# A change to a kernel

A Trainium2 kernel in Tile. Each change is traced through the code before it is run; then its result is given, and at the end why.

## The inputs

From the reference program:

~~~python
kernel_name = 'mk_decoder_preln_d1_seqx_r4_0e5453'
~~~

The reference program's inputs, by name, type and shape:

~~~text
x: float32 [8, 512, 256]
ctx_1024: float32 [8, 512, 256]
L0_attn_W_A: float32 [16, 256]
L0_attn_W_V: float32 [256, 256]
L0_attn_W_O: float32 [256, 256]
L0_attn_b_O: float32 [256]
L0_xattn_WK: float32 [256, 256]
L0_xattn_WV: float32 [256, 256]
L0_xattn_WQ: float32 [256, 256]
L0_ffn_router_w: float32 [256, 16]
L0_ffn_wg_r: float32 [16, 256, 64]
L0_ffn_wu_r: float32 [16, 256, 64]
L0_ffn_wd_r: float32 [16, 64, 256]
L0_ffn_wg_s: float32 [2, 256, 128]
L0_ffn_wu_s: float32 [2, 256, 128]
L0_ffn_wd_s: float32 [2, 128, 256]
~~~

## The kernel

This version passes the check below.

~~~python
from contextlib import ExitStack, nullcontext
import concourse.bass as bass
import concourse.tile as tile
from concourse import mybir
from concourse._compat import with_exitstack
from concourse.masks import make_causal_mask, make_identity
F32 = mybir.dt.float32
I32 = mybir.dt.int32
AF = mybir.ActivationFunctionType
ALU = mybir.AluOpType
AX = mybir.AxisListType
PSUM = bass.MemoryType.PSUM
DRAM = bass.MemoryType.DRAM
P = 128
B, S, D = 8, 512, 256
NT = S // P
KC = D // P
H, HD = 16, 16
NE = 16
MR = 64
NRT = NE * MR // P
NMT = NRT + 2
NSH = 2
GROUPS = ((0, 1, 2, 3, 4, 5), (6, 7))
XW = D + 2
FAR = float(1 << 16)
QT = 4
def n_tiles(g):
    n = (len(GROUPS[g]) * S * 2 + NE * (P - 1)) // P
    return -(-n // QT) * QT
EPS = 1e-5
ZW = P + S
HPT = 4
MASKED = -1e30
def merged(*lists):
    at = [((i + 0.5) / len(x), n, i) for n, x in enumerate(lists) for i in range(len(x))]
    return [lists[n][i] for _, n, i in sorted(at)]
def idle(n):
    return [lambda: None] * n
@with_exitstack
def decoder_layer(ctx: ExitStack, tc: tile.TileContext, x, ctxT, waT, wvT, woT, bo, wkT, xwv, wqT, wr, wg, wu, wd, out):
    nc = tc.nc
    const = ctx.enter_context(tc.tile_pool(name="const", bufs=1))
    sb = ctx.enter_context(tc.tile_pool(name="sb", bufs=2))
    small = ctx.enter_context(tc.tile_pool(name="small", bufs=4))
    dram = ctx.enter_context(tc.tile_pool(name="dram", bufs=2, space=DRAM))
    ps = ctx.enter_context(tc.tile_pool(name="ps", bufs=2, space=PSUM))
    st = [dict() for _ in range(B)]
    def load_x(b):
        st[b]["x"] = sb.tile([P, NT, D], F32, tag="x", bufs=4, name=f"x{b}")
        nc.sync.dma_start(out=st[b]["x"], in_=x[b].rearrange("(c p) d -> p c d", p=P))
    def load_ctx(b):
        st[b]["ctxT"] = sb.tile([P, KC, S], F32, tag="ctxT", bufs=1, name=f"ctxT{b}")
        nc.sync.dma_start(out=st[b]["ctxT"], in_=ctxT[b])
    load_x(0)
    ident = const.tile([P, P], F32, name="ident")
    make_identity(nc, ident)
    mask = const.tile([P, P], F32, name="mask")
    make_causal_mask(nc, mask, MASKED)
    power = const.tile([P, NT], F32, name="power")
    nc.gpsimd.memset(power, -0.5)
    rank_i = sb.tile([P, NT, NE], I32, tag="h", bufs=3, name="rank_i")
    nc.gpsimd.iota(rank_i, pattern=[[0, NT], [-1, NE]], base=NE, channel_multiplier=0)
    rank = const.tile([P, NT, NE], F32, name="rank")
    nc.vector.tensor_copy(rank, rank_i)
    ones = const.tile([P, P], F32, name="ones")
    nc.gpsimd.memset(ones, 1.0)
    before = const.tile([P, P], F32, name="before")
    nc.gpsimd.affine_select(out=before, in_=ones, compare_op=ALU.is_gt, fill=0.0, base=0, pattern=[[1, P]], channel_multiplier=-1)
    def counted(name, shape, pattern, channel):
        i = sb.tile(shape, I32, tag="h", bufs=3, name=f"{name}_i")
        nc.gpsimd.iota(i, pattern=pattern, base=0, channel_multiplier=channel)
        f = const.tile(shape, F32, name=name)
        nc.vector.tensor_copy(f, i)
        return f
    tok = counted("tok", [P, max(len(g) for g in GROUPS) * NT], [[S, max(len(g) for g in GROUPS)], [1, NT]], NT)
    expert_no = counted("expert_no", [P, NE], [[1, NE]], 0)
    def load(name, src, shape, tag=None):
        t = sb.tile(shape, F32, tag=tag, name=name) if tag else const.tile(shape, F32, name=name)
        nc.sync.dma_start(out=t, in_=src)
        return t
    wa_sb = load("wa_sb", waT, [P, KC, H])
    wv_sb = load("wv_sb", wvT, [P, KC, D])
    wq_sb = load("wq_sb", wqT, [P, KC, D], "qT")
    wk_sb = load("wk_sb", wkT, [P, KC, D], "v2")
    load_ctx(0)
    xwv_sb = load("xwv_sb", xwv, [P, KC, D])
    load_x(1)
    wo_sb = load("wo_sb", woT, [P, KC, D])
    bo_sb = load("bo_sb", bo.partition_broadcast(P), [P, 1, D])
    wr_sb = load("wr_sb", wr, [P, KC, NE])
    wg_sb = load("wg_sb", wg[:, :, NRT * P:], [P, KC, NSH * P])
    wu_sb = load("wu_sb", wu[:, :, NRT * P:], [P, KC, NSH * P])
    wd_sb = load("wd_sb", wd[:, NRT:, :], [P, NSH, D])
    wgu_r = const.tile([P, 2, KC, NE * MR], F32, name="wgu_r")
    wdn_d = dram.tile([NE * MR, D], F32, tag="wdn_d", bufs=1, name="wdn_d")
    def load_experts():
        last = st[0]["T_ins"]
        for n, w in enumerate((wg, wu)):
            with tc.issue_after(last):
                last = nc.sync.dma_start(out=wgu_r[:, n], in_=w[:, :, :NE * MR]).ins
        for o in range(2):
            with tc.issue_after(last):
                last = nc.sync.dma_start(out=wdn_d.rearrange("(t o m) d -> o t m d", o=2, m=MR)[o], in_=wd[o * MR:(o + 1) * MR, :NRT, :].rearrange("m t d -> t m d")).ins
    blank = dram.tile([P, XW], F32, tag="blank", bufs=1, name="blank")
    def load_blank():
        t = sb.tile([P, XW], F32, tag="pr", bufs=2, name="blank_sb")
        nc.gpsimd.memset(t, 0.0)
        nc.gpsimd.memset(t[:, 0:1], FAR)
        nc.sync.dma_start(out=blank, in_=t)
    def put_blanks(g, e, behind):
        xg, n, m = grp[g]["xg"], grp[g]["n"], NE // 4 + (e == 3)
        with tc.issue_after(behind):
            ins = nc.sync.dma_start(
                out=bass.AP(xg.tensor, xg.offset + e * (NE // 4) * (n + P) * XW, [[(n + P) * XW, m], [XW, P], [1, XW]]),
                in_=bass.AP(blank.tensor, blank.offset, [[0, m], [XW, P], [1, XW]]),
            ).ins
        tc.declare_no_dep(ins, group=f"send{g}", reason="rows of different places")
        tc.add_to_no_dep_group(f"send{g}", ins)
    grp = []
    for g, bs in enumerate(GROUPS):
        n = len(bs) * S
        first = const.tile([P, NE], F32, name=f"first{g}")
        nc.vector.tensor_scalar(first, expert_no, float(n + P), float(P), ALU.mult, ALU.add)
        xg = dram.tile([NE * (n + P) + P, XW], F32, tag=f"xg{g}", bufs=1, name=f"xg{g}")
        grp.append({
            "g": g, "n": n, "first": first, "xg": xg,
            "yg": dram.tile([2 * n, D], F32, tag=f"yg{g}", bufs=1, name=f"yg{g}"),
        })
    nc.vector.tensor_scalar_mul(wa_sb, wa_sb, HD ** -0.5)
    qk_sb = const.tile([P, KC, D], F32, name="qk_sb")
    def make_qk():
        for m in range(KC):
            pq = ps.tile([P, 512], F32, tag="mm", bufs=3, name=f"pqk{m}")
            for k in range(KC):
                nc.tensor.matmul(pq[:, :D], wq_sb[:, k, m * P:(m + 1) * P], wk_sb[:, k, :], start=(k == 0), stop=(k == KC - 1))
            nc.scalar.mul(qk_sb[:, m, :], pq[:, :D], D ** -0.5)
    v_bufs = [const.tile([P, NT // 2, H, 2 * HD], F32, name=f"vh{i}") for i in range(2)]
    half_i = sb.tile([P, 3], I32, tag="h", bufs=3, name="half_i")
    nc.gpsimd.iota(half_i, pattern=[[0, 3]], base=0, channel_multiplier=1)
    for i in range(2):
        nc.vector.tensor_single_scalar(half_i[:, i:i + 1], half_i[:, 2:3], 4 + i, ALU.logical_shift_right)
    half = const.tile([P, 3], F32, name="half")
    nc.vector.tensor_copy(half, half_i)
    own = half[:, 2:3]
    odd, even = half[:, 0:1], half[:, 1:2]
    nc.vector.scalar_tensor_tensor(odd, half[:, 1:2], -2.0, half[:, 0:1], ALU.mult, ALU.add)
    nc.vector.tensor_scalar(even, odd, -1.0, 1.0, ALU.mult, ALU.add)
    def measured(src, c, stats):
        nc.vector.bn_stats(stats["bn"][:, c, :], src[:, c, :])
        nc.vector.bn_aggr(stats["mv"][:, c, :], stats["bn"][:, c, :])
    def new_stats(b, n):
        return {
            "bn": small.tile([P, NT, 6], F32, tag="bn", name=f"bn{n}_{b}"),
            "mv": small.tile([P, NT, 2], F32, tag="mv", name=f"mv{n}_{b}"),
            "rs": small.tile([P, NT], F32, tag="rs", name=f"rs{n}_{b}"),
        }
    def normed(b, src, stats, n, cs, into=None):
        lo, hi = cs[0], cs[-1] + 1
        ve = small.tile([P, NT], F32, tag="ve", name=f"ve{n}_{b}_{lo}")
        nc.vector.tensor_scalar_add(ve[:, lo:hi], stats["mv"][:, lo:hi, 1], EPS)
        nc.gpsimd.tensor_tensor(stats["rs"][:, lo:hi], ve[:, lo:hi], power[:, lo:hi], ALU.pow)
        got = []
        for c in cs:
            xn = into[:, c, -D:] if into is not None else sb.tile([P, D], F32, tag="xn", bufs=2, name=f"xn{n}_{b}_{c}")
            nc.vector.tensor_scalar(
                xn, src[:, c, :], stats["mv"][:, c, 0:1], stats["rs"][:, c:c + 1], ALU.subtract, ALU.mult
            )
            got.append(xn)
        return got
    def transposed(b, xns, dst, n, cs):
        w = len(cs) * P
        for k in range(KC):
            pt = ps.tile([P, 512], F32, tag="tr", bufs=2, name=f"pt{n}_{b}_{cs[0]}_{k}")
            for i, xn in enumerate(xns):
                nc.tensor.transpose(pt[:, i * P:(i + 1) * P], xn[:, k * P:(k + 1) * P], ident)
            to = dst[:, k, cs[0] * P:cs[0] * P + w]
            if k == 0:
                nc.scalar.copy(to, pt[:, :w])
            else:
                nc.vector.tensor_copy(to, pt[:, :w])
    def ln1(b, cs):
        def f():
            s = st[b]
            if cs[0] == 0:
                s["st1"] = new_stats(b, 1)
                s["xn1"] = sb.tile([P, NT, D], F32, tag="xn1", bufs=1, name=f"xn1_{b}")
            for c in cs:
                measured(s["x"], c, s["st1"])
            normed(b, s["x"], s["st1"], 1, cs, s["xn1"])
        return f
    def steps_front(b):
        s = st[b]
        steps = []
        def tr1(cs):
            def f():
                if cs[0] == 0:
                    s["xnT"] = sb.tile([P, KC, S], F32, tag="xT", bufs=4, name=f"xnT{b}")
                transposed(b, [s["xn1"][:, c, :] for c in cs], s["xnT"], 1, cs)
            return f
        steps += [tr1([0, 1]), tr1([2, 3])]
        def zsoft():
            pz = ps.tile([P, 512], F32, tag="mm", bufs=3, name=f"pz{b}")
            for k in range(KC):
                nc.tensor.matmul(pz[:H, :], wa_sb[:, k, :], s["xnT"][:, k, :], start=(k == 0), stop=(k == KC - 1))
            nm = small.tile([H, 1], F32, tag="znm", name=f"znm{b}")
            nc.vector.tensor_reduce(nm, pz[:H, :], AX.X, ALU.max, negate=True)
            zp = sb.tile([H, ZW], F32, tag="pr", bufs=2, name=f"zp{b}")
            nc.gpsimd.memset(zp[:, :P], 0.0)
            zs = small.tile([H, 1], F32, tag="zs", name=f"zs{b}")
            nc.scalar.activation(zp[:, P:], pz[:H, :], AF.Exp, bias=nm, accum_out=zs)
            zr = small.tile([H, 1], F32, tag="zr", name=f"zr{b}")
            nc.vector.reciprocal(zr, zs)
            nc.vector.tensor_scalar_mul(zp[:, P:], zp[:, P:], zr)
            zd = dram.tile([H, ZW], F32, tag="zd", name=f"zd{b}")
            nc.sync.dma_start(out=zd, in_=zp)
            s["T"] = []
            for q in range(H // HPT):
                t = sb.tile([P, HPT, S], F32, tag="T", bufs=4, name=f"T{b}_{q}")
                src = bass.AP(zd.tensor, zd.offset + q * HPT * ZW + 1, [[1, P], [ZW, HPT], [1, S]])
                s["T_ins"] = nc.sync.dma_start(out=t, in_=src).ins
                s["T"].append(t)
            if 2 <= b < 6:
                for g in range(2):
                    put_blanks(g, b - 2, s["T_ins"])
        steps.append(zsoft)
        def values(jp):
            def f():
                vh = v_bufs[b % 2]
                pv = ps.tile([P, 2, D], F32, tag="mm", bufs=3, name=f"pv{b}_{jp}")
                xr = sb.tile([P, KC, 2, P], F32, tag="h", bufs=3, name=f"xr{b}_{jp}")
                pair = s["xnT"][:, :, 2 * jp * P:2 * (jp + 1) * P]
                nc.scalar.copy(xr, pair.rearrange("p k (i t) -> p k i t", t=P)[:, :, :, ::-1])
                for i in range(2):
                    for k in range(KC):
                        nc.tensor.matmul(pv[:, i, :], xr[:, k, i, :], wv_sb[:, k, :], start=(k == 0), stop=(k == KC - 1))
                for o in range(2):
                    dst = vh[:, jp, o::2, :].rearrange("p h (i d) -> p h i d", d=HD)
                    src = pv.rearrange("p i (h o d) -> p h o i d", o=2, d=HD)[:, :, o]
                    if o == 0:
                        nc.scalar.copy(dst, src)
                    else:
                        nc.vector.tensor_copy(dst, src[:, :, ::-1, :])
            return f
        steps += [values(0), values(1)]
        def queries(m):
            def f():
                if m == 0:
                    s["qT"] = sb.tile([P, KC, S], F32, tag="qT", name=f"qT{b}")
                pq = ps.tile([P, 512], F32, tag="mm", bufs=3, name=f"pq{b}_{m}")
                for k in range(KC):
                    nc.tensor.matmul(pq, qk_sb[:, k, m * P:(m + 1) * P], s["ctxT"][:, k, :], start=(k == 0), stop=(k == KC - 1))
                nc.scalar.copy(s["qT"][:, m, :], pq)
            return f
        def context_values(jp):
            def f():
                if jp == 0:
                    s["v2"] = sb.tile([P, NT, D], F32, tag="v2", name=f"v2_{b}")
                pv = ps.tile([P, 2, D], F32, tag="mm", bufs=3, name=f"pv2_{b}_{jp}")
                for i in range(2):
                    j = 2 * jp + i
                    for k in range(KC):
                        nc.tensor.matmul(pv[:, i, :], s["ctxT"][:, k, j * P:(j + 1) * P], xwv_sb[:, k, :], start=(k == 0), stop=(k == KC - 1))
                nc.scalar.copy(s["v2"][:, 2 * jp:2 * jp + 2, :], pv)
                if jp == 1 and b + 1 < B:
                    load_ctx(b + 1)
            return f
        def bias():
            nc.gpsimd.tensor_tensor(s["x"], s["x"], bo_sb.to_broadcast([P, NT, D]), ALU.add)
        if b == 0:
            steps.append(make_qk)
        steps += [queries(0), queries(1), context_values(0), context_values(1), bias]
        return steps
    def loaded(G, last, engine, ap, most):
        with tc.issue_after(G[last]) if last in G else nullcontext():
            return nc.values_load_multi_w_load_instructions(
                ap, [engine], min_val=0, max_val=most, skip_runtime_bounds_check_because="one-hot sums of constants and counts of rows, bounded by them")[1]
    def steps_back(b):
        s = st[b]
        steps = []
        def conv(hh, jp):
            def f():
                if hh == 0 and jp == 0:
                    s["oT"] = sb.tile([P, KC, S], F32, tag="oT", bufs=1, name=f"oT{b}")
                if jp == 0:
                    s["pc"] = [ps.tile([P, 512], F32, tag="mm", bufs=3, name=f"pc{b}_{hh}_{o}") for o in range(2)]
                for o in range(2):
                    for g in range(4):
                        h = 8 * hh + 2 * g + o
                        nc.tensor.matmul(
                            s["pc"][o][32 * g:32 * g + 32, 2 * jp * P:],
                            v_bufs[b % 2][:, jp, h, :],
                            s["T"][h // HPT][:, h % HPT, :S - 2 * jp * P],
                            start=(jp == 0),
                            stop=(jp == NT // 2 - 1),
                        )
            return f
        def summed(hh):
            def f():
                (pe, po), to = s["pc"], s["oT"][:, hh, :]
                late, moved = (sb.tile([P, S - P], F32, tag="h", bufs=3, name=f"late{b}_{hh}_{i}") for i in range(2))
                nc.scalar.mul(to, pe, even)
                nc.scalar.mul(late, po[:, :S - P], even)
                nc.vector.scalar_tensor_tensor(late, pe[:, :S - P], odd, late, ALU.mult, ALU.add)
                nc.vector.scalar_tensor_tensor(to, po, odd, to, ALU.mult, ALU.add)
                nc.vector.stream_shuffle(moved, late, [*range(HD, 2 * HD), *range(HD)])
                nc.vector.tensor_tensor(to[:, P:], to[:, P:], moved, ALU.add)
            return f
        for hh in range(2):
            steps += [conv(hh, 0), conv(hh, 1), summed(hh)]
        def proj(cp):
            def f():
                if cp == 0:
                    s["st2"] = new_stats(b, 2)
                    s["kT"] = sb.tile([P, KC, S], F32, tag="xT", bufs=4, name=f"kT{b}")
                po = ps.tile([P, 2, D], F32, tag="mm", bufs=3, name=f"po{b}_{cp}")
                for i in range(2):
                    c = 2 * cp + i
                    for k in range(KC):
                        nc.tensor.matmul(po[:, i, :], s["oT"][:, k, c * P:(c + 1) * P], wo_sb[:, k, :], start=(k == 0), stop=(k == KC - 1))
                xs = s["x"][:, 2 * cp:2 * cp + 2, :]
                nc.vector.tensor_tensor(xs, po, xs, ALU.add)
                for c in (2 * cp, 2 * cp + 1):
                    measured(s["x"], c, s["st2"])
                s["xn2", cp] = normed(b, s["x"], s["st2"], 2, [2 * cp, 2 * cp + 1])
            return f
        def tr2(cp):
            def f():
                transposed(b, s["xn2", cp], s["kT"], 2, [2 * cp, 2 * cp + 1])
            return f
        def scores(i):
            def f():
                w = (i + 1) * P
                pc = ps.tile([P, 512], F32, tag="mm", bufs=3, name=f"psc{b}_{i}")
                for k in range(KC):
                    nc.tensor.matmul(pc[:, :w], s["qT"][:, k, i * P:w], s["kT"][:, k, :w], start=(k == 0), stop=(k == KC - 1))
                nc.vector.tensor_tensor(pc[:, w - P:w], pc[:, w - P:w], mask, ALU.add)
                nm = small.tile([P, 1], F32, tag="nm", name=f"nm{b}_{i}")
                nc.vector.tensor_reduce(nm, pc[:, :w], AX.X, ALU.max, negate=True)
                pr = sb.tile([P, ZW], F32, tag="pr", bufs=2, name=f"pr{b}_{i}")
                sm = small.tile([P, 1], F32, tag="sm", name=f"sm{b}_{i}")
                nc.scalar.activation(pr[:, :w], pc[:, :w], AF.Exp, bias=nm, accum_out=sm)
                ri = small.tile([P, 1], F32, tag="ri", name=f"ri{b}_{i}")
                nc.vector.reciprocal(ri, sm)
                s["pr", i], s["ri", i] = pr, ri
            return f
        def probsT(i):
            def f():
                w = (i + 1) * P
                pt = ps.tile([P, 512], F32, tag="tr", bufs=2, name=f"ppt{b}_{i}")
                for j in range(i + 1):
                    nc.tensor.transpose(pt[:, j * P:(j + 1) * P], s["pr", i][:, j * P:(j + 1) * P], ident)
                s["pT", i] = sb.tile([P, S], F32, tag="pT", name=f"pT{b}_{i}")
                if i % 2 == 0:
                    nc.vector.tensor_copy(s["pT", i][:, :w], pt[:, :w])
                else:
                    nc.scalar.copy(s["pT", i][:, :w], pt[:, :w])
            return f
        def attend(i):
            def f():
                pa = ps.tile([P, 512], F32, tag="mm", bufs=3, name=f"pa{b}_{i}")
                for j in range(i + 1):
                    nc.tensor.matmul(pa[:, :D], s["pT", i][:, j * P:(j + 1) * P], s["v2"][:, j, :], start=(j == 0), stop=(j == i))
                xs = s["x"][:, i, :]
                nc.vector.scalar_tensor_tensor(xs, pa[:, :D], s["ri", i], xs, ALU.mult, ALU.add)
                if i == 0:
                    s["st3"] = new_stats(b, 3)
                    s["row"] = [sb.tile([P, NT, XW], F32, tag="row", bufs=2, name=f"row{b}_{r}") for r in range(2)]
                    s["x2T"] = sb.tile([P, KC, S], F32, tag="xT", bufs=4, name=f"x2T{b}")
                measured(s["x"], i, s["st3"])
                if i % 2 == 1:
                    s["xn3", i // 2] = normed(b, s["x"], s["st3"], 3, [i - 1, i], s["row"][0])
                    nc.gpsimd.tensor_copy(s["row"][1][:, i - 1:i + 1, 2:], s["row"][0][:, i - 1:i + 1, 2:])
            return f
        def tr3(cp):
            def f():
                transposed(b, s["xn3", cp], s["x2T"], 3, [2 * cp, 2 * cp + 1])
            return f
        steps += [proj(0), proj(1), tr2(0), scores(0), scores(1), tr2(1), probsT(0), scores(2), probsT(1), attend(0), scores(3),
                  attend(1), probsT(2), attend(2), probsT(3), tr3(0), attend(3), tr3(1)]
        def router():
            pl = ps.tile([P, 512], F32, tag="mm", bufs=3, name=f"pl{b}")
            pl3 = pl[:, :NT * NE].rearrange("p (c e) -> p c e", e=NE)
            for c in range(NT):
                for k in range(KC):
                    nc.tensor.matmul(pl3[:, c, :], s["x2T"][:, k, c * P:(c + 1) * P], wr_sb[:, k, :], start=(k == 0), stop=(k == KC - 1))
            n = [0]
            def new(shape):
                n[0] += 1
                return small.tile(shape, F32, tag=f"r{n[0]}", bufs=1, name=f"r{n[0]}_{b}")
            def wide(t):
                return t.unsqueeze(2).to_broadcast([P, NT, NE])
            tt, red = nc.vector.tensor_tensor, nc.vector.tensor_reduce
            lm, sh, e, su, rc, pb = new([P, NT]), new([P, NT, NE]), new([P, NT, NE]), new([P, NT]), new([P, NT]), new([P, NT, NE])
            red(lm, pl3, AX.X, ALU.max)
            tt(sh, pl3, wide(lm), ALU.subtract)
            nc.scalar.activation(e, sh, AF.Exp)
            red(su, e, AX.X, ALU.add)
            nc.vector.reciprocal(rc, su)
            tt(pb, e, wide(rc), ALU.mult)
            one, top = [], []
            left = pb
            for r in range(2):
                mx, eq, fi, oh = new([P, NT]), new([P, NT, NE]), new([P, NT]), new([P, NT, NE])
                red(mx, left, AX.X, ALU.max)
                tt(eq, left, wide(mx), ALU.is_equal)
                tt(eq, eq, rank, ALU.mult)
                red(fi, eq, AX.X, ALU.max)
                tt(oh, eq, wide(fi), ALU.is_equal)
                one.append(oh)
                top.append(mx)
                if r == 0:
                    left = new([P, NT, NE])
                    nc.vector.scalar_tensor_tensor(left, oh, -2.0, pb, ALU.mult, ALU.add)
            ts = new([P, NT])
            tt(ts, top[0], top[1], ALU.add)
            nc.vector.tensor_scalar_add(ts, ts, 1e-9)
            tr = new([P, NT])
            nc.vector.reciprocal(tr, ts)
            for r in range(2):
                tt(s["row"][r][:, :, 1], top[r], tr, ALU.mult)
            s["oh"] = one
        def ranked():
            g, bi = where[b]
            G = grp[g]
            tt, red = nc.vector.tensor_tensor, nc.vector.tensor_reduce
            both = small.tile([P, NT, NE], F32, tag="both", bufs=1, name=f"both{b}")
            tt(both, s["oh"][0], s["oh"][1], ALU.add)
            pk = ps.tile([P, 2, NT, NE], F32, tag="mm", bufs=3, name=f"pk{b}")
            nc.tensor.matmul(pk[:, 0], before, both, start=True, stop=True)
            nc.tensor.matmul(pk[:, 1], ones, both, start=True, stop=True)
            run = small.tile([P, NT + 1, NE], F32, tag="run", bufs=2, name=f"run{b}")
            nc.vector.tensor_copy(run[:, 0], G["first"] if bi == 0 else G["run"][:, NT])
            for c in range(NT):
                tt(run[:, c + 1], run[:, c], pk[:, 1, c], ALU.add)
            G["run"] = run
            at = small.tile([P, NT, NE], F32, tag="at", bufs=1, name=f"at{b}")
            tt(at, pk[:, 0], run[:, :NT], ALU.add)
            place = small.tile([P, 2, NT], I32, tag="place", bufs=2, name=f"place{b}")
            for r in range(2):
                hit = small.tile([P, NT, NE], F32, tag="hit", bufs=2, name=f"hit{b}_{r}")
                tt(hit, s["oh"][r], at, ALU.mult)
                spot = small.tile([P, NT], F32, tag="spot", bufs=2, name=f"spot{b}_{r}")
                red(spot, hit, AX.X, ALU.add)
                nc.vector.tensor_copy(place[:, r], spot)
                nc.vector.tensor_scalar_add(s["row"][r][:, :, 0], tok[:, bi * NT:(bi + 1) * NT], float(r * G["n"]))
            s["place"] = place
        def send(r):
            def f():
                g, bi = where[b]
                for c in range(NT):
                    ins = nc.gpsimd.indirect_dma_start(
                        out=grp[g]["xg"][:, :],
                        out_offset=bass.IndirectOffsetOnAxis(ap=s["place"][:, r, c:c + 1], axis=0),
                        in_=s["row"][r][:, c, :],
                        in_offset=None,
                    ).ins
                    if (bi, c, r) != (0, 0, 0):
                        tc.declare_no_dep(ins, group=f"send{g}", reason="rows of different places")
                    tc.add_to_no_dep_group(f"send{g}", ins)
            return f
        steps += [router, ranked, send(0), send(1)]
        return steps
    def steps_shared(b):
        s = st[b]
        steps = []
        def hidden(mt):
            def f():
                pg = ps.tile([P, 512], F32, tag="gu", bufs=3, name=f"pg{b}_{mt}")
                pu = ps.tile([P, 512], F32, tag="gu", bufs=3, name=f"pu{b}_{mt}")
                for w, p in ((wg_sb, pg), (wu_sb, pu)):
                    for k in range(KC):
                        nc.tensor.matmul(p, w[:, k, mt * P:(mt + 1) * P], s["x2T"][:, k, :], start=(k == 0), stop=(k == KC - 1))
                h = sb.tile([P, S], F32, tag="h", bufs=3, name=f"h{b}_{mt}")
                nc.scalar.activation(h, pg, AF.Tanh, scale=0.5)
                nc.vector.scalar_tensor_tensor(h, h, 1.0, pg, ALU.add, ALU.mult)
                nc.vector.scalar_tensor_tensor(h, h, 0.5, pu, ALU.mult, ALU.mult)
                s["h", mt] = h
            return f
        steps += [hidden(mt) for mt in range(NSH)]
        def down(cp):
            def f():
                pd = ps.tile([P, 2, D], F32, tag="gu", bufs=3, name=f"pd{b}_{cp}")
                for i in range(2):
                    c = 2 * cp + i
                    for mt in range(NSH):
                        nc.tensor.matmul(pd[:, i, :], s["h", mt][:, c * P:(c + 1) * P], wd_sb[:, mt, :], start=(mt == 0), stop=(mt == NSH - 1))
                xs = s["x"][:, 2 * cp:2 * cp + 2, :]
                nc.vector.tensor_tensor(xs, pd, xs, ALU.add)
                if cp == 1 and b in GROUPS[0]:
                    s["kept"] = dram.tile([P, NT, D], F32, tag="kept", bufs=B, name=f"kept{b}")
                    nc.sync.dma_start(out=s["kept"], in_=s["x"])
            return f
        steps += [down(cp) for cp in range(2)]
        return steps
    def tiled(g):
        G = grp[g]
        T = n_tiles(g)
        tt = nc.vector.tensor_tensor
        def new(n, shape=(P, NE), dt=F32):
            return small.tile(list(shape), dt, tag=n, bufs=1, name=f"{n}_{g}")
        def per_tile(n, of, dt=F32):
            w, out = new("held"), new(n, (P, 1), dt)
            tt(w, here, of, ALU.mult)
            nc.vector.tensor_reduce(out, w, AX.X, ALU.add)
            return out
        n = new("count")
        tt(n, G["run"][:, NT], G["first"], ALU.subtract)
        whole = new("whole", dt=I32)
        nc.vector.tensor_scalar_add(whole, n, float(P - 1))
        nc.vector.tensor_single_scalar(whole, whole, 7, ALU.logical_shift_right)
        tl = new("tl")
        nc.vector.tensor_copy(tl, whole)
        end = new("end")
        nc.vector.tensor_tensor_scan(end, ones[:, :NE], tl, 0.0, ALU.mult, ALU.add)
        begin = new("begin")
        tt(begin, end, tl, ALU.subtract)
        here = new("here")
        nc.vector.tensor_scalar(here, begin, own, None, ALU.is_le)
        nc.vector.scalar_tensor_tensor(here, end, own, here, ALU.is_gt, ALU.mult)
        past = new("past")
        nc.vector.tensor_scalar(past, begin, own, -float(P), ALU.subtract, ALU.mult)
        ex = per_tile("ex", expert_no)
        row = new("row")
        tt(row, past, G["first"], ALU.add)
        fit = new("fit")
        nc.vector.scalar_tensor_tensor(fit, G["run"][:, NT], -float(P), row, ALU.add, ALU.min)
        last = new("last", (P, 1))
        nc.vector.tensor_reduce(last, here, AX.X, ALU.add)
        nc.vector.tensor_scalar(last, last, -float(NE * (G["n"] + P)), float(NE * (G["n"] + P)), ALU.mult, ALU.add)
        row0 = per_tile("row0", fit)
        tt(row0, row0, last, ALU.add)
        G["table"] = row0, ex
        tt(row, row, fit, ALU.subtract)
        G["had"] = per_tile("had", row)
    def tabled(g):
        G = grp[g]
        T = n_tiles(g)
        pt = ps.tile([P, 512], F32, tag="tr", bufs=2, name=f"ptab{g}")
        for i, a in enumerate(G["table"]):
            nc.tensor.transpose(pt[:1, i * P:(i + 1) * P], a, ident)
        G["row0"] = const.tile([1, T], I32, name=f"row0_{g}")
        nc.vector.tensor_copy(G["row0"], pt[:1, :T])
        had = small.tile([P, T], F32, tag="hit", bufs=2, name=f"had_of{g}")
        nc.vector.tensor_scalar_mul(had, ident[:, :T], G["had"])
        nc.tensor.matmul(pt[:, 2 * P:2 * P + T], ones, had, start=True, stop=True)
        G["far"] = const.tile([P, T], F32, name=f"far{g}")
        nc.vector.tensor_scalar(G["far"], pt[:, 2 * P:2 * P + T], own, FAR, ALU.is_gt, ALU.mult)
        G["col"] = const.tile([1, T], I32, name=f"col{g}")
        nc.vector.tensor_scalar_mul(G["col"], pt[:1, P:P + T], float(MR))
    def steps_routed(g):
        G = grp[g]
        steps = []
        def fetch(q):
            def f():
                xs = sb.tile([P, QT, XW], F32, tag="T" if g else "xs", bufs=4 if g else 3, name=f"xs{g}_{q}")
                r0s = loaded(G, "sp", mybir.EngineType.SP, G["row0"][:, q * QT:(q + 1) * QT], NE * (G["n"] + P))
                for i, r0 in enumerate(r0s):
                    G["sp"] = nc.sync.dma_start(out=xs[:, i, :], in_=G["xg"][bass.ds(r0, P), :]).ins
                G["xs", q] = xs
            return f
        def pick(q):
            def f():
                wgu = sb.tile([P, QT, 2, KC, MR], F32, tag="wgu", bufs=2, name=f"wgu{g}_{q}")
                es = loaded(G, "act", mybir.EngineType.Activation, G["col"][:, q * QT:(q + 1) * QT], (NE - 1) * MR)
                for i, e in enumerate(es):
                    G["act"] = nc.scalar.copy(wgu[:, i], wgu_r[:, :, :, bass.ds(e, MR)]).ins
                wdn = sb.tile([P, QT // 2, D], F32, tag="wdn", bufs=3, name=f"wdn{g}_{q}")
                for eng, name, engine, i0, cols in (
                    (nc.scalar, "act", None, 2, es[2:]),
                    (nc.sync, "sp", mybir.EngineType.SP, 0, G["col"][:, q * QT:q * QT + 2]),
                ):
                    if engine is not None:
                        cols = loaded(G, name, engine, cols, (NE - 1) * MR)
                    for i, e in enumerate(cols):
                        G[name] = eng.dma_start(out=wdn[i * MR:(i + 1) * MR, i0 // 2, :], in_=wdn_d[bass.ds(e, MR), :]).ins
                G["wgu", q], G["wdn", q] = wgu, wdn
            return f
        def turn(q):
            def f():
                xs = G["xs", q]
                G["to", q] = small.tile([P, QT], I32, tag="to", bufs=3, name=f"to{g}_{q}")
                nc.vector.tensor_tensor(G["to", q], xs[:, :, 0], G["far"][:, q * QT:(q + 1) * QT], ALU.max)
                xT = sb.tile([P, KC, QT, P], F32, tag="xsT", name=f"xsT{g}_{q}")
                for k in range(KC):
                    pt = ps.tile([P, 512], F32, tag="tr", bufs=2, name=f"pxt{g}_{q}_{k}")
                    for i in range(QT):
                        nc.tensor.transpose(pt[:, i * P:(i + 1) * P], xs[:, i, 2 + k * P:2 + (k + 1) * P], ident)
                    to = xT[:, k].rearrange("p i t -> p (i t)")
                    if k == 0:
                        nc.scalar.copy(to, pt)
                    else:
                        nc.vector.tensor_copy(to, pt)
                G["xT", q] = xT
            return f
        def hidden(q):
            def f():
                wgu, xT = G["wgu", q], G["xT", q]
                p = ps.tile([P, 2, QT // 2, P], F32, tag="gu", bufs=3, name=f"pgu{g}_{q}")
                for n in range(2):
                    for j in range(QT // 2):
                        for k in range(KC):
                            for o in range(2):
                                i = 2 * j + o
                                nc.tensor.matmul(p[o * MR:(o + 1) * MR, n, j, :], wgu[:, i, n, k, :], xT[:, k, i, :], start=(k == 0), stop=(k == KC - 1))
                h = sb.tile([P, QT // 2, P], F32, tag="rh", bufs=2, name=f"rh{g}_{q}")
                nc.scalar.activation(h, p[:, 0], AF.Tanh, scale=0.5)
                nc.vector.scalar_tensor_tensor(h, h, 1.0, p[:, 0], ALU.add, ALU.mult)
                nc.vector.scalar_tensor_tensor(h, h, 0.5, p[:, 1], ALU.mult, ALU.mult)
                G["h", q] = h
            return f
        def down(q):
            def f():
                h, wdn = G["h", q], G["wdn", q]
                py = [ps.tile([P, QT // 2, D], F32, tag="gu", bufs=3, name=f"py{g}_{q}_{o}") for o in range(2)]
                for j in range(QT // 2):
                    for o in range(2):
                        nc.tensor.matmul(py[o][:, j, :], h[o * MR:(o + 1) * MR, j, :], wdn[o * MR:(o + 1) * MR, j, :], start=True, stop=True)
                if g == 0:
                    y = [sb.tile([P, D], F32, tag="y", bufs=5, name=f"y{g}_{q}_{i}") for i in range(QT)]
                else:
                    y = sb.tile([P, QT, D], F32, tag="xT", bufs=4, name=f"y{g}_{q}")
                    y = [y[:, i, :] for i in range(QT)]
                for o in range(2):
                    for j in range(QT // 2):
                        i = 2 * j + o
                        w = G["xs", q][:, i, 1:2]
                        if j == 0:
                            nc.scalar.mul(y[i], py[o][:, j, :], w)
                        else:
                            nc.vector.tensor_scalar_mul(y[i], py[o][:, j, :], w)
                        ins = nc.gpsimd.indirect_dma_start(
                            out=G["yg"][:, :],
                            out_offset=bass.IndirectOffsetOnAxis(ap=G["to", q][:, i:i + 1], axis=0),
                            in_=y[i],
                            in_offset=None,
                            bounds_check=2 * G["n"] - 1,
                            oob_is_err=False,
                        ).ins
                        if (q, o, j) != (0, 0, 0):
                            tc.declare_no_dep(ins, group=f"take{g}", reason="rows of different tokens")
                        tc.add_to_no_dep_group(f"take{g}", ins)
            return f
        nq = n_tiles(g) // QT
        steps += [lambda: tiled(g), lambda: tabled(g), fetch(0), fetch(1), pick(0), fetch(2)]
        if g:
            steps.append(fetch(3))
        steps.append(turn(0))
        for q in range(nq + 1):
            if q + 1 < nq:
                steps += [pick(q + 1), turn(q + 1)]
            if q < nq:
                steps.append(hidden(q))
            if q + 3 + g < nq:
                steps.append(fetch(q + 3 + g))
            if q > 0:
                steps.append(down(q - 1))
        return steps
    def steps_join(g):
        G = grp[g]
        steps = []
        def keep(bi):
            def f():
                b = GROUPS[g][bi]
                x = sb.tile([P, NT, D], F32, tag=("oT", "xn1", "ctxT")[bi % 3], bufs=1, name=f"xj{b}")
                nc.sync.dma_start(out=x, in_=st[b]["kept"])
                G["xj", bi] = x
            return f
        def take(bi):
            def f():
                y = [sb.tile([P, NT, D], F32, tag=tag, name=f"yj{GROUPS[g][bi]}_{tag}") for tag in ("qT", "v2")]
                for r in range(2):
                    rows = r * G["n"] + bi * S
                    nc.sync.dma_start(out=y[r], in_=G["yg"][rows:rows + S, :].rearrange("(p c) d -> p c d", c=NT))
                G["yj", bi] = y
            return f
        def join(bi):
            def f():
                b = GROUPS[g][bi]
                x, y = G["xj", bi] if g == 0 else st[b]["x"], G["yj", bi]
                for r in range(2):
                    nc.vector.tensor_tensor(x, x, y[r], ALU.add)
                nc.sync.dma_start(out=out[b].rearrange("(c p) d -> p c d", p=P), in_=x)
            return f
        n = len(GROUPS[g])
        return [keep(bi) for bi in range(n) if g == 0], [take(bi) for bi in range(n)], [join(bi) for bi in range(n)]
    where = {b: (g, i) for g, bs in enumerate(GROUPS) for i, b in enumerate(bs)}
    early, late = steps_routed(0), steps_routed(1)
    dispatch, early = [early[0], *idle(4), *early[1:6], *idle(12)], early[6:]
    first_late = GROUPS[1][0]
    early = [early[:16], early[16:48], early[48:]]
    ln = [[ln1(b, [0, 1]), ln1(b, [2, 3])] for b in range(B)]
    for f in [*ln[0], *steps_front(0), *ln[1]]:
        f()
    for b in range(B):
        if b + 2 < B:
            load_x(b + 2)
        now = [steps_back(b)]
        if b > 0:
            now.append(steps_shared(b - 1))
        if b + 1 < B:
            now.append(steps_front(b + 1) + (ln[b + 2] if b + 2 < B else []))
        if b >= first_late:
            now.append([*(dispatch if b == first_late else []), *early[b - first_late]])
        if b == B - 1:
            router, ranked, *send = now[0][-4:]
            hidden, down = now[1][:NSH], now[1][NSH:]
            now[:2] = now[0][:-4], hidden
        for f in merged(*now):
            f()
        if b == 0:
            load_blank()
        if b == 1:
            load_experts()
    hidden, rest = (lambda x: (x[:NSH], x[NSH:]))(steps_shared(B - 1))
    gap = early[-1]
    q = len(gap) // 4
    for f in [router, *down, *gap[:q], ranked, hidden[0], send[0], *gap[q:2 * q], send[1], *gap[2 * q:3 * q], late[0], hidden[1], late[1],
              *late[2:6], *gap[3 * q:], *rest]:
        f()
    keeps, takes, joins = steps_join(0)
    n = len(keeps)
    old = [keeps[0], takes[0], keeps[1], takes[1]]
    for i in range(n):
        old.append(joins[i])
        if i + 2 < n:
            old += [keeps[i + 2], takes[i + 2]]
    keeps, takes, joins = steps_join(1)
    for f in merged(late[6:], old):
        f()
    for f in [*keeps, *takes, *joins]:
        f()
_OUTS = [((B, S, D), "float32")]
def _laid_out(i):
    import numpy as np
    def rows(a):
        return a.reshape(-1, P, a.shape[-1]).transpose(1, 0, 2)
    def experts(r, s):
        return rows(np.concatenate([r.transpose(1, 0, 2).reshape(D, -1), s.transpose(1, 0, 2).reshape(D, -1)], axis=1))
    ctxT = i["ctx_1024"].reshape(B, S, KC, P).transpose(0, 3, 2, 1)
    return {
        "x": i["x"],
        "ctxT": ctxT,
        "waT": rows(i["L0_attn_W_A"].T),
        "wvT": rows(i["L0_attn_W_V"].T),
        "woT": rows(i["L0_attn_W_O"].T),
        "bo": i["L0_attn_b_O"].reshape(1, D),
        "wkT": rows(i["L0_xattn_WK"].T),
        "xwv": rows(i["L0_xattn_WV"]),
        "wqT": rows(i["L0_xattn_WQ"].T),
        "wr": rows(i["L0_ffn_router_w"]),
        "wg": experts(i["L0_ffn_wg_r"], i["L0_ffn_wg_s"]),
        "wu": experts(i["L0_ffn_wu_r"], i["L0_ffn_wu_s"]),
        "wd": rows(np.concatenate([i["L0_ffn_wd_r"].reshape(-1, D), i["L0_ffn_wd_s"].reshape(-1, D)], axis=0)),
    }
def kernel(**inputs):
    import numpy as _np
    import concourse.bacc as _bacc
    import concourse.tile as _tile
    from concourse import mybir as _mybir
    from concourse.bass_utils import run_bass_kernel_spmd as _run
    nc = _bacc.Bacc("TRN2", target_bir_lowering=False, num_devices=1)
    arrays, args = {}, []
    for name, a in _laid_out({k: _np.asarray(v) for k, v in inputs.items()}).items():
        a = _np.ascontiguousarray(a)
        arrays[f"in_{name}_dram"] = a
        args.append(nc.dram_tensor(f"in_{name}_dram", a.shape, _mybir.dt.from_np(a.dtype), kind="ExternalInput").ap())
    for i, (shape, dtype) in enumerate(_OUTS):
        dt = _mybir.dt.from_np(_np.dtype(dtype))
        args.append(nc.dram_tensor(f"out_{i}_dram", shape, dt, kind="ExternalOutput").ap())
    with _tile.TileContext(nc) as tc:
        decoder_layer(tc, *args)
    r = _run(nc, [arrays], core_ids=[0])
    return r.results[0]["out_0_dram"]
~~~

## The check

Each version is built for the chip and then run in the instruction-level simulator with its race detector on. The run must end, and the outputs must be finite and agree with the reference within bounds. A version can fail by a data race, a semaphore race, a deadlock, NaN or inf, wrong values, a read of memory that it has not written, or a refusal by the build. The simulator fills memory that was never written with NaN and refuses most reads of bytes that still belong to an earlier tile. Tile gives a tile its slot at its first write; tiles of one tag take their slots in the order in which the code first writes them, while other ready work may be reordered; a deadlock over slots is found when the kernel is built.

## Change 1, to the kernel above

~~~diff
--- before.py
+++ after.py
@@ -37,6 +37,16 @@
     return [lists[n][i] for _, n, i in sorted(at)]
 def idle(n):
     return [lambda: None] * n
+def named(names, steps):
+    names = names.split()
+    assert len(names) == len(steps)
+    return dict(zip(names, steps))
+BACK = "c00 c01 s0 c10 c11 s1 p0 p1 t20 sc0 sc1 t21 pt0 sc2 pt1 at0 sc3 at1 pt2 at2 pt3 t30 at3 t31 rt rk sd0 sd1 sd2 sd3 sd4 sd5 sd6 sd7"
+FRONT = "tr0 tr1 z v0 v1 q0 q1 cv0 cv1 bias"
+ORDER = """
+c00 c01 s0 c10 c11 s1 +tr0 +tr1 -rk -h0 p0 -sd0 -sd1 -sd2 p1 -h1 +z t20 -sd3 -sd4 -sd5 +v0 sc0 sc1 t21 +v1 pt0 sc2 pt1 +q0
+at0 sc3 at1 -sd6 pt2 +q1 at2 pt3 -d0 t30 at3 -sd7 +cv0 +cv1 +bias -d1 t31 ++l0 rt ++l1
+"""
 @with_exitstack
 def decoder_layer(ctx: ExitStack, tc: tile.TileContext, x, ctxT, waT, wvT, woT, bo, wkT, xwv, wqT, wr, wg, wu, wd, out):
     nc = tc.nc
@@ -135,7 +145,7 @@
             for k in range(KC):
                 nc.tensor.matmul(pq[:, :D], wq_sb[:, k, m * P:(m + 1) * P], wk_sb[:, k, :], start=(k == 0), stop=(k == KC - 1))
             nc.scalar.mul(qk_sb[:, m, :], pq[:, :D], D ** -0.5)
-    v_bufs = [const.tile([P, NT // 2, H, 2 * HD], F32, name=f"vh{i}") for i in range(2)]
+    vh = const.tile([P, NT // 2, H, 2 * HD], F32, name="vh")
     half_i = sb.tile([P, 3], I32, tag="h", bufs=3, name="half_i")
     nc.gpsimd.iota(half_i, pattern=[[0, 3]], base=0, channel_multiplier=1)
     for i in range(2):
@@ -226,7 +236,6 @@
         steps.append(zsoft)
         def values(jp):
             def f():
-                vh = v_bufs[b % 2]
                 pv = ps.tile([P, 2, D], F32, tag="mm", bufs=3, name=f"pv{b}_{jp}")
                 xr = sb.tile([P, KC, 2, P], F32, tag="h", bufs=3, name=f"xr{b}_{jp}")
                 pair = s["xnT"][:, :, 2 * jp * P:2 * (jp + 1) * P]
@@ -267,10 +276,8 @@
             return f
         def bias():
             nc.gpsimd.tensor_tensor(s["x"], s["x"], bo_sb.to_broadcast([P, NT, D]), ALU.add)
-        if b == 0:
-            steps.append(make_qk)
         steps += [queries(0), queries(1), context_values(0), context_values(1), bias]
-        return steps
+        return named(FRONT, steps)
     def loaded(G, last, engine, ap, most):
         with tc.issue_after(G[last]) if last in G else nullcontext():
             return nc.values_load_multi_w_load_instructions(
@@ -289,7 +296,7 @@
                         h = 8 * hh + 2 * g + o
                         nc.tensor.matmul(
                             s["pc"][o][32 * g:32 * g + 32, 2 * jp * P:],
-                            v_bufs[b % 2][:, jp, h, :],
+                            vh[:, jp, h, :],
                             s["T"][h // HPT][:, h % HPT, :S - 2 * jp * P],
                             start=(jp == 0),
                             stop=(jp == NT // 2 - 1),
@@ -445,22 +452,21 @@
                 nc.vector.tensor_copy(place[:, r], spot)
                 nc.vector.tensor_scalar_add(s["row"][r][:, :, 0], tok[:, bi * NT:(bi + 1) * NT], float(r * G["n"]))
             s["place"] = place
-        def send(r):
+        def send(r, c):
             def f():
                 g, bi = where[b]
-                for c in range(NT):
-                    ins = nc.gpsimd.indirect_dma_start(
-                        out=grp[g]["xg"][:, :],
-                        out_offset=bass.IndirectOffsetOnAxis(ap=s["place"][:, r, c:c + 1], axis=0),
-                        in_=s["row"][r][:, c, :],
-                        in_offset=None,
-                    ).ins
-                    if (bi, c, r) != (0, 0, 0):
-                        tc.declare_no_dep(ins, group=f"send{g}", reason="rows of different places")
-                    tc.add_to_no_dep_group(f"send{g}", ins)
-            return f
-        steps += [router, ranked, send(0), send(1)]
-        return steps
+                ins = nc.gpsimd.indirect_dma_start(
+                    out=grp[g]["xg"][:, :],
+                    out_offset=bass.IndirectOffsetOnAxis(ap=s["place"][:, r, c:c + 1], axis=0),
+                    in_=s["row"][r][:, c, :],
+                    in_offset=None,
+                ).ins
+                if (bi, c, r) != (0, 0, 0):
+                    tc.declare_no_dep(ins, group=f"send{g}", reason="rows of different places")
+                tc.add_to_no_dep_group(f"send{g}", ins)
+            return f
+        steps += [router, ranked, *[send(r, c) for r in range(2) for c in range(NT)]]
+        return named(BACK, steps)
     def steps_shared(b):
         s = st[b]
         steps = []
@@ -492,7 +498,7 @@
                     nc.sync.dma_start(out=s["kept"], in_=s["x"])
             return f
         steps += [down(cp) for cp in range(2)]
-        return steps
+        return named("h0 h1 d0 d1", steps)
     def tiled(g):
         G = grp[g]
         T = n_tiles(g)
@@ -579,7 +585,7 @@
         def turn(q):
             def f():
                 xs = G["xs", q]
-                G["to", q] = small.tile([P, QT], I32, tag="to", bufs=3, name=f"to{g}_{q}")
+                G["to", q] = small.tile([P, QT], I32, tag="to", bufs=4, name=f"to{g}_{q}")
                 nc.vector.tensor_tensor(G["to", q], xs[:, :, 0], G["far"][:, q * QT:(q + 1) * QT], ALU.max)
                 xT = sb.tile([P, KC, QT, P], F32, tag="xsT", name=f"xsT{g}_{q}")
                 for k in range(KC):
@@ -617,7 +623,7 @@
                     for o in range(2):
                         nc.tensor.matmul(py[o][:, j, :], h[o * MR:(o + 1) * MR, j, :], wdn[o * MR:(o + 1) * MR, j, :], start=True, stop=True)
                 if g == 0:
-                    y = [sb.tile([P, D], F32, tag="y", bufs=5, name=f"y{g}_{q}_{i}") for i in range(QT)]
+                    y = [sb.tile([P, D], F32, tag="y", bufs=8, name=f"y{g}_{q}_{i}") for i in range(QT)]
                 else:
                     y = sb.tile([P, QT, D], F32, tag="xT", bufs=4, name=f"y{g}_{q}")
                     y = [y[:, i, :] for i in range(QT)]
@@ -629,33 +635,37 @@
                             nc.scalar.mul(y[i], py[o][:, j, :], w)
                         else:
                             nc.vector.tensor_scalar_mul(y[i], py[o][:, j, :], w)
-                        ins = nc.gpsimd.indirect_dma_start(
-                            out=G["yg"][:, :],
-                            out_offset=bass.IndirectOffsetOnAxis(ap=G["to", q][:, i:i + 1], axis=0),
-                            in_=y[i],
-                            in_offset=None,
-                            bounds_check=2 * G["n"] - 1,
-                            oob_is_err=False,
-                        ).ins
-                        if (q, o, j) != (0, 0, 0):
-                            tc.declare_no_dep(ins, group=f"take{g}", reason="rows of different tokens")
-                        tc.add_to_no_dep_group(f"take{g}", ins)
+                G["y", q] = y
+            return f
+        def put(q, n):
+            def f():
+                o, j = divmod(n, 2)
+                i = 2 * j + o
+                ins = nc.gpsimd.indirect_dma_start(
+                    out=G["yg"][:, :],
+                    out_offset=bass.IndirectOffsetOnAxis(ap=G["to", q][:, i:i + 1], axis=0),
+                    in_=G["y", q][i],
+                    in_offset=None,
+                    bounds_check=2 * G["n"] - 1,
+                    oob_is_err=False,
+                ).ins
+                if (q, n) != (0, 0):
+                    tc.declare_no_dep(ins, group=f"take{g}", reason="rows of different tokens")
+                tc.add_to_no_dep_group(f"take{g}", ins)
             return f
         nq = n_tiles(g) // QT
-        steps += [lambda: tiled(g), lambda: tabled(g), fetch(0), fetch(1), pick(0), fetch(2)]
-        if g:
-            steps.append(fetch(3))
-        steps.append(turn(0))
-        for q in range(nq + 1):
-            if q + 1 < nq:
-                steps += [pick(q + 1), turn(q + 1)]
-            if q < nq:
-                steps.append(hidden(q))
-            if q + 3 + g < nq:
-                steps.append(fetch(q + 3 + g))
-            if q > 0:
-                steps.append(down(q - 1))
-        return steps
+        first = [lambda: tiled(g), lambda: tabled(g), *[fetch(q) for q in range(3 + g)], pick(0), turn(0)]
+        quads = []
+        for q in range(nq + 2):
+            x = [pick(q + 1), turn(q + 1)] if q + 1 < nq else []
+            x += [put(q - 2, 2)] if q > 1 else []
+            x += [hidden(q)] if q < nq else []
+            x += [put(q - 2, 3)] if q > 1 else []
+            x += [down(q - 1)] if 0 < q <= nq else []
+            x += [fetch(q + 3 + g)] if q + 3 + g < nq else []
+            x += [put(q - 1, 0), put(q - 1, 1)] if 0 < q <= nq else []
+            quads.append(x)
+        return first, quads
     def steps_join(g):
         G = grp[g]
         steps = []
@@ -685,38 +695,49 @@
         n = len(GROUPS[g])
         return [keep(bi) for bi in range(n) if g == 0], [take(bi) for bi in range(n)], [join(bi) for bi in range(n)]
     where = {b: (g, i) for g, bs in enumerate(GROUPS) for i, b in enumerate(bs)}
-    early, late = steps_routed(0), steps_routed(1)
-    dispatch, early = [early[0], *idle(4), *early[1:6], *idle(12)], early[6:]
-    first_late = GROUPS[1][0]
-    early = [early[:16], early[16:48], early[48:]]
+    first, quads = steps_routed(0)
+    first1, quads1 = steps_routed(1)
     ln = [[ln1(b, [0, 1]), ln1(b, [2, 3])] for b in range(B)]
-    for f in [*ln[0], *steps_front(0), *ln[1]]:
+    fronts, backs = [steps_front(b) for b in range(B)], [steps_back(b) for b in range(B)]
+    shared = [steps_shared(b) for b in range(B)]
+    for f in ln[0]:
         f()
+    for n in FRONT.split():
+        if n == "q0":
+            make_qk()
+        fronts[0][n]()
+    for f in ln[1]:
+        f()
+    def iteration(b):
+        x = dict(backs[b])
+        if b > 0:
+            x |= {f"-{n}": f for n, f in [*shared[b - 1].items(), *backs[b - 1].items()]}
+        if b + 1 < B:
+            x |= {f"+{n}": f for n, f in fronts[b + 1].items()}
+        if b + 2 < B:
+            x |= named("++l0 ++l1", ln[b + 2])
+        return [x[n] for n in ORDER.split() if n in x]
+    def flat(x):
+        return [f for y in x for f in y]
     for b in range(B):
         if b + 2 < B:
             load_x(b + 2)
-        now = [steps_back(b)]
-        if b > 0:
-            now.append(steps_shared(b - 1))
-        if b + 1 < B:
-            now.append(steps_front(b + 1) + (ln[b + 2] if b + 2 < B else []))
-        if b >= first_late:
-            now.append([*(dispatch if b == first_late else []), *early[b - first_late]])
-        if b == B - 1:
-            router, ranked, *send = now[0][-4:]
-            hidden, down = now[1][:NSH], now[1][NSH:]
-            now[:2] = now[0][:-4], hidden
-        for f in merged(*now):
+        now = iteration(b)
+        if b == 6:
+            now = merged(now, idle(8) + first[:1] + idle(4) + first[1:] + idle(8) + flat(quads[:5]))
+        elif b == 7:
+            now = merged(now, flat(quads[5:13]))
+        for f in now:
             f()
         if b == 0:
             load_blank()
         if b == 1:
             load_experts()
-    hidden, rest = (lambda x: (x[:NSH], x[NSH:]))(steps_shared(B - 1))
-    gap = early[-1]
+    last, sh = backs[B - 1], shared[B - 1]
+    gap = flat(quads[13:])
     q = len(gap) // 4
-    for f in [router, *down, *gap[:q], ranked, hidden[0], send[0], *gap[q:2 * q], send[1], *gap[2 * q:3 * q], late[0], hidden[1], late[1],
-              *late[2:6], *gap[3 * q:], *rest]:
+    for f in [last["rk"], *gap[:q], sh["h0"], *[last[f"sd{i}"] for i in range(8)], *gap[q:2 * q], sh["h1"], first1[0],
+              *gap[2 * q:3 * q], *first1[1:-1], *gap[3 * q:], sh["d0"], sh["d1"], first1[-1]]:
         f()
     keeps, takes, joins = steps_join(0)
     n = len(keeps)
@@ -726,7 +747,7 @@
         if i + 2 < n:
             old += [keeps[i + 2], takes[i + 2]]
     keeps, takes, joins = steps_join(1)
-    for f in merged(late[6:], old):
+    for f in merged(flat(quads1), old):
         f()
     for f in [*keeps, *takes, *joins]:
         f()
~~~

### Trace

1. Hunks in order.
 - Host helpers `named`, `BACK`, `FRONT` and `ORDER` replace list merging in the main loop.
 - `v_bufs` (two SBUF tiles) becomes one tile, `vh`.
 - `make_qk` moves to the prologue.
 - `send(r)` is split into eight steps `sd0`..`sd7`, each one indirect DMA from a `row` tile into `xg`.
 - `to` goes from 3 to 4 buffers, and `y` from 5 to 8.
 - The writes into `yg` move out of `down` into `put(q, n)`.
 - `steps_routed` returns `first` and `quads`.
 - The driver delays `rk` and `sd*` of batch b to iteration b+1, and merges routed work of group 0 into iterations 6 and 7.

2. Name counts. `steps_back` yields 6 + 18 + 2 + 8 = 34 steps, and `BACK` holds 24 + `rt` + `rk` + 8 = 34. `FRONT` has 10 names for tr1×2, zsoft, values×2, queries×2, context_values×2 and bias, also 10. The asserts hold.

3. Single `vh`. Could `+v0` overwrite values that batch b still needs? `c00 c01 s0 c10 c11 s1` stand first in `ORDER`, and `+v0` is the 22nd entry. The reads are traced before the overwrite, so Tile adds the dependency. In the prologue `v0 v1` precede iteration 0. Closed.

4. Tag `h`, 3 slots. `s0` and `s1` take and drop `late`/`moved`. Then `-h0` and `-h1` hold two slots until `-d1`. `xr` of `+v0` and then of `+v1` pass through the third. No circle. Tag `xT`, 4 slots: x2T(b-1), xnT(b+1), kT(b), x2T(b) are four at most, and x2T(b-1) ends at `-h1`.

5. Tag `row`, 2 slots. `row{b+1}_1` is first written by the GpSimd copy in `at1`, while `-sd6` and `-sd7`, which read `row{b}_1`, come later in `ORDER`. Deadlock? The sends need `place` and the old row, neither produced after that copy. They are ready work and may be issued first, after which the slot is released. `row{b+1}_0` needs only sd0..sd3, which are traced earlier. No cycle is seen.

6. `to` and `y`. In quad q, `turn(q+1)` writes `to(q+1)` while `put(q-2,2)` is pending: q-2, q-1, q, q+1 make four, which fits. `down(q-1)` follows `put(q-2,3)`, so at most four old and four new `y` tiles exist, which fits 8. In `put`, `o, j = divmod(n, 2)` and `i = 2 * j + o` give i = 0, 2, 1, 3; each tile is put once, after `G["y", q] = y`. Space: `vh` frees 4 KiB per partition and `y` adds 3 KiB.

7. The delayed `rk`/`sd` against routed work of group 0. Batch 5 is the last of `GROUPS[0]`. Its `rk` and `sd0..7` now run in iteration 6, as `-rk`, `-sd0`.. . Iteration 6 also merges `idle(8) + first[:1] + idle(4) + first[1:] + idle(8) + flat(quads[:5])`. Is `tiled(0)`, that is `first[0]`, placed after `-rk`? The positions are needed.

8. Length of `iteration(6)`: 25 back entries (24 and `rt`), 13 with `-`, 10 with `+`, and no `++` since 8 is not below B. N = 48. `-rk` has index 8: c00 c01 s0 c10 c11 s1 +tr0 +tr1 fill 0..7. Its key is 8.5/48 = 0.177.

9. Length of the other list. `n_tiles(0)`: (6144 + 2032)//128 = 63, rounded up to 64, so nq = 16. `first` has tiled, tabled, fetch×3, pick, turn = 7. Quads 0..4 hold 4 (pick, turn, hidden, fetch), 7, 9, 9, 9 = 38. M = 8 + 1 + 4 + 6 + 8 + 38 = 65. `tiled(0)` has index 8, key 8.5/65 = 0.131. That is below 0.177 and below `+tr0` at 6.5/48 = 0.135. So `tiled(0)` is called before `-rk` of batch 5.

10. Effect in `tiled(0)`. It reads `G["run"][:, NT]`. At that call `G["run"]` is the tile set by `G["run"] = run` in `ranked` of batch 4, run in iteration 5. That is a Python binding, so no scheduling repairs it. `n` counts the 5·512·2 = 5120 rows of batches 0..4 instead of 6144. `tl`, `begin`, `end`, `fit` and `row0` are all built from that count.

11. Fetches too: `tabled` has key 13.5/65 = 0.208, `fetch(0)` 14.5/65 = 0.223, and `-sd0` 11.5/48 = 0.240. The first fetches are also traced before any send of batch 5. The sends, traced later, would wait for those reads. Does that close a circle? `fetch(6)`, key 53.5/65 = 0.823, precedes `-sd7` at 41.5/48 = 0.865 and waits for the xs slot freed by `down(3)`, whose inputs are picks, turns, `fetch(3)`, `hidden(3)` and PSUM tiles. None of these needs `-sd6`, `-sd7` or the `row` copy, so no circle is found. Nor is there a race, as the reads and writes of `xg` get ordinary edges outside the send group.

12. Could the later fetches still pick up batch 5 by luck? `fit` is `min(run - P, row)`, so each window ends at the row count after batch 4. Rows of batch 5 for an expert lie beyond that end. Surplus tiles get `row0 = NE*(n+P)`, the blank block with FAR. The overlap at the front is masked by `far`. So no tile holds a row of batch 5. Blank rows were put in by z of batches 2..5, all before iteration 6, so what is read is finite.

13. Consequence. Destination rows in `yg` come from column 0: `tok` plus `r * n`, so batch 5 owns rows 2560..3071 and 5632..6143. No `put` names them; FAR is over `bounds_check` and skipped. `yg` is never filled otherwise. `take(5)` loads `rows = r * n + 5 * S` of `yg`, 512 rows each. Those DRAM bytes were never written and hold the simulator's NaN. `join(5)` adds them to x and stores to `out[5]`.

14. Rest, briefly. Tail: `last["rk"]` and the sends of batch 7 come before `first1[0]` and the fetches of group 1, so group 1 is counted properly. `sh["h0"]`, `sh["h1"]` read x2T(7) before group 1's `y` tiles take the `xT` slots.

15. Weighing. The `row` inversion stays a slot wait without a cycle. The table of group 0 built before batch 5 is ranked is certain on every schedule, since it lies in Python order. Its first visible effect should be NaN from unwritten `yg` rows flowing into the join and the output. Reporting it as a plain read of unwritten memory is the nearest alternative; with NaN fill the forecast is NaN in batch 5's output.

Verdict before the run: it produces NaN or inf (chance of passing: 4 in 100).

### Result

The version produced NaN or inf.

~~~text
NonfiniteError: yg0_131 has 131072 nan elements, 100%
~~~

## Trying a fix

Steps 9 to 13 found it: the 131072 NaN elements reported for `yg0_131` equal 512 rows of 256, one `take(5)` load. Batch 5 must be ranked and sent before group 0's dispatch; popping those steps into iteration 5's end keeps every other delayed send and the routed merge.

~~~diff
--- before.py
+++ after.py
@@ -724,4 +724,6 @@
             load_x(b + 2)
         now = iteration(b)
+        if b == GROUPS[0][-1]:
+            now += [backs[b].pop(n) for n in BACK.split()[-9:]]
         if b == 6:
             now = merged(now, idle(8) + first[:1] + idle(4) + first[1:] + idle(8) + flat(quads[:5]))
~~~

The last nine names of `BACK` are `rk` and `sd0` to `sd7`. Once popped, `iteration(6)` skips them, so it has 39 steps, and `tiled(0)` and every fetch follow all of batch 5's sends. No tile is added, and `row` is under less pressure. The remaining risk is a slot circle from the shifted merge, or a race or wrong value in group 1 that the NaN hid; neither is seen in the printed order. Chance of passing: 85 in 100.

The patched version passed the check.

The run confirms that the version builds, ends and agrees with the reference; it was not run on a chip. The patch cures the fault, since `tiled(0)` now reads a total over six batches. It gives up the spreading of batch 5's `rk` and eight sends over iteration 6. The remaining 39 steps also merge with the routed work at shifted keys. `ranked` of batch 7 already precedes `first1[0]`, so no second place needs mending.

## Why change 1 failed

`G["run"]` is a Python name: a reader gets whichever tile it was bound to at the call, and Tile can order only the accesses so named. The last batch of a group must therefore be ranked before `tiled` is called, and its sends must be called before the fetches that need its rows, since a read waits only for writes traced before it. The delay of `-rk` by one iteration broke this at the group's boundary. Before the change, `steps_back(5)` ranked and sent batch 5 inside iteration 5, ahead of the dispatch in iteration 6.

A chip would be harmed (not run): `out[5]` would add whatever DRAM held and lose its routed term.

The trace in hindsight. The forecast of the failing run was right in kind. Steps 8 to 10 decided it: recounted, the lists hold 48 and 65 steps, and the count is 5·512·2 = 5120. Steps 12 and 13 carry it to the unwritten rows. One sentence of step 12 is too strong: with `fit` as a minimum, an expert's windows end at or before the row count after batch 4, not each at it; no window reaches a row of batch 5 either way. Step 15 puts the first sign too late: "flowing into the join and the output". The message names `yg0_131`, so the NaN was likely reported on the DRAM source that `take` reads, not on the output.

The result also bears out step 5: a deadlock over slots is found when the kernel is built, and this version was built and ran as far as the NaN. The patched version keeps the same inversion for the batches whose sends are still delayed into the next iteration, and it too builds and passes.

To carry over. When a producer step is delayed into the next loop iteration, check the last member of each group: any step that reads a Python-bound running total, or memory that the delayed step writes, must be called after that member's producer, because Tile orders only what the calls actually named, and in the order of the calls.
